# A change to a kernel

A Trainium2 kernel in raw Bass. Each change is traced through the code before it is run; then its result is given, and at the end why.

## The inputs

From the reference program:

~~~python
kernel_name = 'mk_audio_tower_d2_tok_audfeat1024_r4_10583d'
~~~

The reference program's inputs, by name, type and shape:

~~~text
x: float32 [64, 64, 256]
L0_tok_W1: float32 [1024, 256]
L0_tok_b1: float32 [256]
L0_tok_W2: float32 [256, 256]
L0_tok_b2: float32 [256]
L0_attn_w_q: float32 [256, 256]
L0_attn_w_k: float32 [256, 256]
L0_attn_w_v: float32 [256, 256]
L0_attn_w_o: float32 [256, 256]
L0_ffn_w_gate: float32 [256, 8]
L0_ffn_w_expert: float32 [256, 256]
L0_ffn_b_expert: float32 [256]
L1_attn_phazor_real: float32 [256]
L1_attn_phazor_imag: float32 [256]
L1_attn_phazor_init_real: float32 [256]
L1_attn_phazor_init_imag: float32 [256]
L1_attn_last_conv_real: float32 [256]
L1_attn_last_conv_imag: float32 [256]
L1_ffn_Wg: float32 [256, 8]
L1_ffn_W1: float32 [8, 256, 512]
L1_ffn_W2: float32 [8, 256, 512]
L1_ffn_W3: float32 [8, 512, 256]
~~~

## The kernel

This version passes the check below. Parts that the changes do not touch are left out, as marked.

~~~python
from contextlib import ExitStack
import concourse.bass as bass
from concourse import mybir
F32 = mybir.dt.float32
BF16 = mybir.dt.bfloat16
I32 = mybir.dt.int32
ALU = mybir.AluOpType
ACT = mybir.ActivationFunctionType
AX = mybir.AxisListType.X
def audio_tower_kernel(
    nc, x, W1, b1, W2, b2, w_q, w_k, w_v, w_o, w_gate, w_expert, b_expert,
    ph_re, ph_im, pi_re, pi_im, lc_re, lc_im, Wg, M1, M2, M3, out,
):
    P = 128
    B, V, T_IN = x.shape
    DM = W1.shape[1]
    CH = DM // P
    STRIDE = 8
    L = T_IN // STRIDE
    NTOK = B * L
    TILES = NTOK // P
    TS = 4
    STEPS = TILES // TS
    SB = B // STEPS
    SN = TS * P
    BT = P // L
# ... lines 27 to 29 left out
    VW = HD + 1
# ... lines 31 to 33 left out
    HID = M1.shape[2]
# ... lines 35 to 37 left out
    EARLY = 2 * TS
    FIRST = TILES - TS
    FULL_EARLY, FULL = ((2 * n * P - E * (P - 1) + P - 1) // P for n in (EARLY, FIRST))
# ... lines 41 to 47 left out
    HALVED = [FULL + n for n, kind in enumerate(ORDER) if kind == "T"]
# ... lines 49 to 55 left out
    xs = nc.dram_tensor("mixture_rows_in", [NTOK, DM], F32, kind="Internal").ap()
# ... lines 57 to 59 left out
    with ExitStack() as ctx:
        def sb(name, shape, dt=F32):
            return ctx.enter_context(nc.sbuf_tensor(name, shape, dt))
        def sem(name):
            return ctx.enter_context(nc.semaphore(name))
        def part(t, lo, n):
            a = t[:]
            if len(a.shape) > 2:
                a = a.rearrange(" ".join(["p"] + [f"d{i}" for i in range(len(a.shape) - 1)]) + " -> p ("
                                + " ".join(f"d{i}" for i in range(len(a.shape) - 1)) + ")")
            return a[:, lo:lo + n]
# ... lines 71 to 73 left out
        ones_b = sb("ones_b", [P, P], BF16)
# ... lines 75 to 86 left out
        W2s = sb("W2s", [P, CH, DM])
        b1c = sb("b1c", [P, CH])
        WT = sb("WT", [P, CH, 4, DM], BF16)
        WE = sb("WE", [P, CH, DE])
        bias3 = sb("bias3", [P, 2, DM], BF16)
        Wgs = sb("Wgs", [P, CH, E])
        M1s = sb("M1s", [P, E, CH, HID])
        M2s = sb("M2s", [P, E, CH, HID])
# ... lines 95 to 116 left out
        xT3 = sb("xT3", [P, CH * SN])[:]
        RT = sb("RT", [P, CH * SN])[:]
        X4 = [part(m, 0, TS * DM).rearrange("p (t d) -> p t d", t=TS) for m in (Eb, PT, x1, vtok)]
        VX_W = BT * TS * NH * VW
# ... lines 121 to 129 stand in the diff
        Vx = part(M1s, 0, BT * TS * NH * VW).rearrange("p (b t h n) -> p b t h n", b=BT, t=TS, h=NH)
        xT = part(x1, 0, CH * SN).rearrange("p (c n) -> p c n", c=CH)
        wraw = part(KT, 0, 4 * CH * DM).rearrange("p (w n) -> p w n", w=4)
        wter = PT[:].rearrange("p a h k -> p (a h k)").bitcast(BF16).rearrange("p (w c n) -> p w c n", w=4, c=CH)
        uR = [part(ktok, u * CH * SN, CH * SN) for u in range(2)]
        uI = part(qtok, 0, CH * SN)
        ra = part(N3, 0, 8 * TILES * E).rearrange("p (s t e) -> p s t e", s=8, t=TILES)
        biases = part(N3, 0, 2 * DM).rearrange("p (a d) -> p a d", a=2)
# ... lines 138 to 206 left out
        psum = ctx.enter_context(nc.psum_tensor("psum", [P, 8, 512], F32))
        bank = [psum[:, i, :] for i in range(8)]
        def banks(i):
            return psum[:, i:i + 2, :].rearrange("p a b -> p (a b)")
        d_w1, d_w1_rest, d_x0, d_x1, d_w2, d_b, d_att = (
            sem(n) for n in "d_w1 d_w1_rest d_x0 d_x1 d_w2 d_b d_att".split())
        d_we, d_vec, d_moe, d_m3, d_vp = (
            sem(n) for n in "d_we d_vec d_moe d_m3 d_vp".split())
        d_xs = [sem(f"d_xs{i}") for i in range(STEPS)]
        d_fetch0, d_fetch1, d_deliver = (sem(n) for n in "d_fetch0 d_fetch1 d_deliver".split())
        v_spare_free, p_spare_rank, v_spare_hot, p_spare = (
            sem(n) for n in "v_spare_free p_spare_rank v_spare_hot p_spare".split())
        d_rows = [sem(f"d_rows{i}") for i in range(STEPS)]
        v_gate_table, v_gate_slot, p_gate_table = (
            sem(n) for n in "v_gate_table v_gate_slot p_gate_table".split())
        g_const, g_pow, g_input_im, g_turned, v_state_re, v_state_im = (
            sem(n) for n in "g_const g_pow g_input_im g_turned v_state_re v_state_im".split())
        g_decay = sem("g_decay")
        v_tile, v_dst, v_ssm_added = (sem(n) for n in "v_tile v_dst v_ssm_added".split())
        v_chain, v_ask, v_batch_in, v_xq_rows, v_batch_att, v_oq_rows = (
            sem(n) for n in "v_chain v_ask v_batch_in v_xq_rows v_batch_att v_oq_rows".split())
        v_att_added, v_norm2, v_scales, v_qk, v_less_max, v_probsT = (
            sem(n) for n in "v_att_added v_norm2 v_scales v_qk v_less_max v_probsT".split())
        v_att_rows, v_abs_sum, v_ternary, v_ssm_out, v_mask = (
            sem(n) for n in "v_att_rows v_abs_sum v_ternary v_ssm_out v_mask".split())
        v_mask2, v_slot_expert, v_exp, v_gated, v_gate_in = (
            sem(n) for n in "v_mask2 v_slot_expert v_exp v_gated v_gate_in".split())
        v_logit_gap, v_norm3_in, v_norm4_in, v_columns_read, v_hot, v_row, v_src = (
            sem(n) for n in "v_logit_gap v_norm3_in v_norm4_in v_columns_read v_hot v_row v_src".split())
        v_kept, v_ffn_added, v_ranked, v_scan_in = (sem(n) for n in "v_kept v_ffn_added v_ranked v_scan_in".split())
        v_norm1_in, v_att_scale, a_norm1, a_att_quant, a_in_quant, a_norm2 = (
            sem(n) for n in "v_norm1_in v_att_scale a_norm1 a_att_quant a_in_quant a_norm2".split())
        p_abs_sum, p_ternaryT, p_layer1, p_layer2, p_batch_in, p_xqT = (
            sem(n) for n in "p_abs_sum p_ternaryT p_layer1 p_layer2 p_batch_in p_xqT".split())
        p_qkv, p_scores, p_values, p_batch_att, p_oqT, p_proj = (
            sem(n) for n in "p_qkv p_scores p_values p_batch_att p_oqT p_proj".split())
        p_norm2T, p_expert, p_places, p_places2, p_norm3T, p_ssm_rows = (
            sem(n) for n in "p_norm2T p_expert p_places p_places2 p_norm3T p_ssm_rows".split())
        p_norm4T, p_logits, p_slotT, p_up_h, p_up_g, p_actT = (
            sem(n) for n in "p_norm4T p_logits p_slotT p_up_h p_up_g p_actT".split())
        p_down, p_table = (
            sem(n) for n in "p_down p_table".split())
        a_norm3, a_norm4, a_ternaryT, a_pad, a_hidden, a_xqT = (
            sem(n) for n in "a_norm3 a_norm4 a_ternaryT a_pad a_hidden a_xqT".split())
        a_qkv, a_exp, a_oqT, a_norm2T, a_norm3T, a_norm4T = (
            sem(n) for n in "a_qkv a_exp a_oqT a_norm2T a_norm3T a_norm4T".split())
        a_pair_gate, a_gate, a_decay, a_slotT, a_silu, a_actT = (
# ... lines 254 to 261 stand in the diff
                eng.wait_ge(s, n)
        def done(slot, lag):
# ... lines 264 to 272 left out
        LAGS = range(6)
        A_LAG, B_LAG, C_LAG, D_LAG, N_LAG, S_LAG = LAGS
# ... lines 275 to 292 stand in the diff
            sp.dma_start(W2s[:], W2.rearrange("(c p) d -> p c d", p=P)).then_inc(d_w2, 16)
            load_x(1)
            sp.dma_start(WE[:, :, 0:DM], w_expert.rearrange("(c p) d -> p c d", p=P)).then_inc(d_we, 16)
# ... lines 296 to 304 stand in the diff
                sp.wait_ge(a_qkv, TS * (i + 1))
                if i > 0:
                    sp.wait_ge(p_values, BT * i)
                for b in range(BT):
                    for t in range(TS):
# ... lines 310 to 320 stand in the diff
            sp.dma_start(M1s[:], M1.rearrange("e (c p) h -> p e c h", p=P)).then_inc(d_moe, 16)
            for i in range(STEPS):
                sp.wait_ge(a_norm4, TS * (i + 1))
                sp.dma_start(xs_tiles[:, TS * i:TS * (i + 1), :], X4[i]).then_inc(d_xs[i], 16)
                sp.wait_ge(v_ssm_added, i + 1)
                sp.dma_start(out_tiles[:, TS * i:TS * (i + 1), :], H[:, TS * i:TS * (i + 1), :]).then_inc(d_rows[i], 16)
            sp.wait_ge(d_deliver, delivered(SLOTS - 1))
        @block.gpsimd
        def _(pool):
# ... lines 330 to 345 left out
            bm = batch_mean[:].rearrange("p (a b) -> p a b", b=L)
            gp.affine_select(out=bm, in_=bm, compare_op=ALU.is_ge, fill=0.0, base=0,
                             pattern=[[-L, BT], [0, L]], channel_multiplier=1).then_inc(g_const, 1)
            pool.wait_ge(g_const, 16)
            gp.affine_select(out=bm, in_=bm, compare_op=ALU.is_ge, fill=0.0, base=L - 1,
                             pattern=[[L, BT], [0, L]], channel_multiplier=-1).then_inc(g_const, 1)
# ... lines 352 to 362 left out
            def power(dst, src):
                asked[0] += 1
                pool.wait_ge(v_ask, asked[0])
                gp.tensor_tensor(dst, src, mhalf[:, 0:src.shape[-1]], ALU.pow).then_inc(g_pow, 1)
# ... lines 367 to 374 left out
            def turn_re(i):
                uRs = uR[i % 2]
                pool.wait_ge(v_state_re, i + 1)
                gp.tensor_tensor(cbl(uRs), cbl(uRs), table(CT[:, :, 0:L]), ALU.mult).then_inc(g_turned, 1)
            def turn_im(i):
                pool.wait_ge(v_state_im, i + 1)
                gp.tensor_tensor(cbl(uI), cbl(uI), table(ST[:, :, 0:L]), ALU.mult).then_inc(g_turned, 1)
            for slot in range(SLOTS_OF_STEPS):
                iA, iB, iC, iD, iN, iS = (step_of(slot, lag) for lag in LAGS)
# ... lines 384 to 425 left out
            def fetch(j):
# ... lines 427 to 437 left out
                rows = xs[0:(EARLY if j < FULL_EARLY else FIRST) * P, :] if j < FULL else xs
# ... lines 439 to 441 left out
            def deliver(j):
# ... lines 443 to 447 left out
                if j < FULL_EARLY:
                    to = out_rows[0:EARLY * P, :]
                elif j < FULL:
                    to = out_rows[0:FIRST * P, :]
                else:
                    to = out_rows
# ... lines 454 to 472 left out
            for j in range(SLOTS):
                split = j - 1 in HALVED
# ... lines 475 to 486 left out
                if split:
                    deliver_high(j - 1)
                elif j > 0:
                    deliver(j - 1)
            deliver(SLOTS - 1)
        @block.scalar
        def _(act):
# ... lines 494 to 515 stand in the diff
            act.dma_start(b1c[:], b1.rearrange("(c p) -> p c", p=P), allow_slow_non_contiguous=True).then_inc(d_b, 16)
            act.dma_start(biases[:, 0, :], b2.partition_broadcast(P)).then_inc(d_b, 16)
# ... lines 518 to 520 left out
            def exps(i, batches):
                for b in batches:
                    act.wait_ge(v_less_max, BT * i + b + 1)
                    a.activation(Eb[:, b % 2], Eb[:, b % 2], ACT.Exp).then_inc(a_exp, 1)
# ... lines 525 to 532 left out
            def att_columns(i):
                act.wait_ge(p_oqT, i + 1)
                wait(act, p_proj, TS * i)
                a.activation(oqT[:].rearrange("p c n -> p (c n)"), bank[3].bitcast(BF16), ACT.Copy).then_inc(a_oqT, 1)
# ... lines 537 to 547 left out
            def norm2_columns(i):
                act.wait_ge(p_norm2T, i + 1)
                a.activation(xT.rearrange("p c n -> p (c n)"), banks(0), ACT.Copy).then_inc(a_norm2T, 1)
            def expert_rows(i, tiles=range(TS)):
                wait(act, v_ffn_added, i)
                for t in tiles:
                    act.wait_ge(p_expert, TS * i + t + 1)
                    a.activation(EO[:, t, :], bank[6 + t % 2][:, 0:DE], ACT.Copy).then_inc(a_expert, 1)
            def keys_masked(i):
                act.wait_ge(v_qk, i + 1)
                kT = ktok[:, 1, :].rearrange("p (t n k) -> p t n k", t=TS, n=DBLK)
                for h in range(2):
                    r = a.activation(KT[:, :, :, 32 * h:32 * (h + 1)], kT, ACT.Copy, scale=head_mask[:, h:h + 1])
                r.then_inc(a_k_masked, 1)
            for slot in range(SLOTS_OF_STEPS):
                iA, iB, iC, iD, iN, iS = (step_of(slot, lag) for lag in LAGS)
                together = iB is not None and iD is not None
                def embed(i):
                    for k in range(2):
                        act.wait_ge(p_layer2, TS * i + 2 * (k + 1))
# ... lines 568 to 597 stand in the diff
                    act.wait_ge(v_norm1_in, together_of(iB))
                    wait(act, p_expert, TS * done(slot - 1, D_LAG))
                    wait(act, v_xq_rows, iB)
                    for t in range(TS):
                        r = a.activation(x1[:, t, :], H[:, TS * iB + t, :], ACT.Identity, bias=nm1[:, t:t + 1],
# ... lines 603 to 609 left out
                if iC is not None and (together or iA is None):
                    exps(iC, range(0, 2))
                if together:
                    act.wait_ge(v_scales, iB + 1)
# ... lines 614 to 619 stand in the diff
                        a.activation(WT[:, c].rearrange("p w d -> p (w d)"), bank[4 + c].bitcast(BF16), ACT.Copy
                                     ).then_inc(a_ternaryT, 1)
# ... lines 622 to 635 stand in the diff
                    embed(iA)
                if iB is not None:
# ... lines 638 to 642 left out
                    for t in range(TS):
# ... lines 644 to 648 left out
                        a.activation(vtok[:, t, :, 0:HD],
                                     bank[(2, 4)[t % 2]][:, 0:DM].rearrange("p (h d) -> p h d", d=HD),
                                     ACT.Copy, scale=SB1["sw"][:, 2, t:t + 1]).then_inc(a_qkv, 1)
# ... lines 652 to 655 left out
                if iN is not None:
# ... lines 657 to 661 left out
                    a.activation(xT3, banks(0), ACT.Copy).then_inc(a_norm3T, 1)
# ... lines 663 to 673 left out
            def norm4_columns(i):
                act.wait_ge(p_norm4T, i + 1)
                wait(act, p_logits, i)
                a.activation(x4T[i].rearrange("p c n -> p (c n)"), banks(0), ACT.Copy).then_inc(a_norm4T, 1)
            def table_rows(n):
                act.wait_ge(v_hot, n + 1)
                a.activation(tables[n][:, :, :, 1, :], in_slot[n], ACT.Copy, scale=row_p[:, 0:1]).then_inc(a_part, 1)
# ... lines 681 to 722 left out
            def slot_rows(j, u):
                act.wait_ge(p_slotT, j + 1)
                a.activation(xrT[:, u].rearrange("p c n -> p (c n)"), bank[0][:, 0:DM], ACT.Copy).then_inc(a_slotT, 1)
# ... lines 726 to 728 left out
            def slot_act(j, u):
                act.wait_ge(p_actT, j + 1)
                a.activation(actT[:, u].rearrange("p c n -> p (c n)"), bank[4 + u], ACT.Copy).then_inc(a_actT, 1)
# ... lines 732 to 778 left out
        def _(dve):
# ... lines 780 to 788 left out
            def ask(ins):
                asked[0] += 1
# ... lines 791 to 806 stand in the diff
            own()
# ... lines 808 to 820 left out
            own(ln(v.tensor_scalar(wm[:], bank[2][:, 0:4], 1.0 / (DM * DM), 1e-5, ALU.mult, ALU.max)))
# ... lines 822 to 833 stand in the diff
            ln(v.tensor_scalar(t[10], t[9], 0.0, None, ALU.is_equal))
            own()
            ln(v.tensor_tensor(bias_rest, bias_rest, mid, ALU.subtract))
            ln(v.scalar_tensor_tensor(bias3[:], mid, ident[:, 1:2], bias3[:], ALU.mult, ALU.add))
            ln(v.tensor_tensor(t[9], t[9], t[10], ALU.add))
            own()
            v.scalar_tensor_tensor(bias3[:], bias_rest, ident[:, 2:3], bias3[:], ALU.mult, ALU.add).then_inc(v_biases, 1)
# ... lines 841 to 851 left out
            dve.wait_ge(a_weights, 1)
            allw = wraw.rearrange("p w n -> p (w n)")
# ... lines 854 to 870 stand in the diff
                    ln(v.tensor_tensor(q[0], CT[:, :, 1:n + 1], cn, ALU.mult))
                    ln(v.tensor_tensor(q[1], ST[:, :, 1:n + 1], sn, ALU.mult))
                    ln(v.tensor_tensor(q[2], CT[:, :, 1:n + 1], sn, ALU.mult))
                    ln(v.tensor_tensor(q[3], ST[:, :, 1:n + 1], cn, ALU.mult))
                    own()
                    ln(v.tensor_tensor(CT[:, :, n + 1:2 * n + 1], q[0], q[1], ALU.subtract))
# ... lines 877 to 882 stand in the diff
                ln(v.tensor_tensor(q[1], ST[:, :, 0:L], bc(3), ALU.mult))
                ln(v.tensor_tensor(q[2], CT[:, :, 0:L], bc(3), ALU.mult))
                ln(v.tensor_tensor(q[3], ST[:, :, 0:L], bc(2), ALU.mult))
                own()
                ln(v.tensor_tensor(Wr[:], q[0], q[1], ALU.add))
                ln(v.tensor_tensor(Wi[:], q[3], q[2], ALU.subtract))
                own()
                c1, s1 = CT[:, :, 1:2], ST[:, :, 1:2]
                ln(v.tensor_tensor(one(t[14]), one(vec[:, 4, :]), c1, ALU.mult))
                ln(v.tensor_tensor(one(t[15]), one(vec[:, 5, :]), s1, ALU.mult))
                ln(v.tensor_tensor(one(t[16]), one(vec[:, 4, :]), s1, ALU.mult))
                ln(v.tensor_tensor(one(t[17]), one(vec[:, 5, :]), c1, ALU.mult))
                own()
                ln(v.tensor_tensor(t[14], t[14], t[15], ALU.subtract))
                ln(v.tensor_tensor(t[16], t[16], t[17], ALU.add))
                own()
                dve.wait_ge(a_decay, 1)
                ln(v.tensor_tensor(t[18], t[14], t[4], ALU.mult))
                ln(v.scalar_tensor_tensor(t[19], t[16], -1.0, t[4], ALU.mult, ALU.mult))
# ... lines 902 to 936 left out
            def less_max(i, b, found):
# ... lines 938 to 942 left out
                v.tensor_tensor(Eb[:, b % 2], score_rows(b), m, ALU.subtract).then_inc(v_less_max, 1)
# ... lines 944 to 1098 left out
            def att_quant(i):
                dve.wait_ge(a_att_quant, i + 1)
                wait(dve, p_oqT, i)
                v.tensor_scalar(oq[:], O[i % 2][:], MAGIC, 127.0, ALU.subtract, ALU.min).then_inc(v_oq_rows, 1)
# ... lines 1103 to 1135 left out
            def att_rows(i):
                dve.wait_ge(p_values, BT * (i + 1))
                wait(dve, p_norm2T, i - 1)
                HB = NH // 4
                rows = [bank[2 + k][:, 0:HB * TS * VW].rearrange("p (h t n) -> p h t n", h=HB, t=TS)
# ... lines 1141 to 1149 left out
            for slot in range(SLOTS_OF_STEPS):
                iA, iB, iC, iD, iN, iS = (step_of(slot, lag) for lag in LAGS)
                if iD is not None:
                    Oi = O[iD % 2]
                if iB is not None:
# ... lines 1155 to 1161 stand in the diff
                        own()
                        v.tensor_tensor(SB1["bs"][:, 0, :], SB1["bs"][:, 1, :], SB1["rstd"][:], ALU.mult
# ... lines 1164 to 1180 left out
                if iB is not None:
# ... lines 1182 to 1193 left out
                    if not together:
                        dve.wait_ge(v_scales, iB + 1)
                        for t_ in range(TS):
                            ln(v.tensor_scalar(x1[:, t_, :], x1[:, t_, :], SB1["s"][:, t_:t_ + 1], MAGIC,
                                               ALU.mult, ALU.add))
# ... lines 1199 to 1204 stand in the diff
                    v.tensor_scalar(xq[:], x1[:], MAGIC, 127.0, ALU.subtract, ALU.min).then_inc(v_xq_rows, 1)
                if iN is not None:
# ... lines 1207 to 1211 left out
                    state_re(iS)
                if iC is not None:
# ... lines 1214 to 1233 stand in the diff
                    att_added(iD)
                if iS is not None:
                    state_im(iS)
                if iC is not None and iA is None:
# ... lines 1238 to 1241 left out
                if iD is not None:
                    att_norm2(iD)
# ... lines 1244 to 1249 stand in the diff
                    state_turn(0)
                    state_re(1)
# ... lines 1252 to 1254 left out
            eb = lambda a_, n_: a_.rearrange("p (a e) -> p a e", a=1).to_broadcast([P, n_, E])
            kt = lambda a_, n_: a_.rearrange("p k (t a) -> p k t a", a=1).to_broadcast([P, 2, a_.shape[2], n_])
# ... lines 1257 to 1272 left out
            def next_best(lo, n):
# ... lines 1274 to 1279 left out
                v.tensor_tensor(rs[:, 3, ts], rs[:, 2, ts], rs[:, 0, ts], ALU.subtract).then_inc(v_logit_gap, 1)
# ... lines 1281 to 1285 left out
            def first_slots(counts, n, ts):
# ... lines 1287 to 1321 left out
                rows = row_in_slot(0, n)
# ... lines 1323 to 1645 left out
        def _(pe):
            mm = nc.tensor.matmul
            tr = nc.tensor.transpose
# ... lines 1649 to 1679 stand in the diff
                        mm(z, h1T[:, c, P * t:P * (t + 1)], W2s[:, c, :], start=(c == 0), stop=False)
                    mm(z, ones_b[:], bias3[:, 0, :], start=False, stop=True).then_inc(p_layer2, 1)
# ... lines 1682 to 1782 left out
            def batch_mean_in(i, slot):
                pe.wait_ge(v_batch_in, i + 1)
                wait(pe, v_att_rows, done(slot - 1, C_LAG))
                mm(bank[2][:, 0:TS], batch_mean[:], SB1["bs"][:, 0, :], start=True, stop=True).then_inc(p_batch_in, 1)
# ... lines 1787 to 1795 left out
            def qkv(i, slot):
# ... lines 1797 to 1802 left out
                for t in range(TS):
                    wait(pe, a_qkv, TS * i + t - 1)
                    for c in range(CH):
                        mm(bank[(3, 5)[t % 2]], xqT[:, c, P * t:P * (t + 1)],
                           WT[:, c, 0:2, :].rearrange("p w d -> p (w d)"), start=(c == 0), stop=(c == CH - 1))
                    for c in range(CH):
                        last = mm(bank[(2, 4)[t % 2]][:, 0:DM], xqT[:, c, P * t:P * (t + 1)],
                                  WT[:, c, 2, :], start=(c == 0), stop=(c == CH - 1))
                    last.then_inc(p_qkv, 1)
# ... lines 1812 to 1822 stand in the diff
                for w in range(4):
                    for o in range(CH):
# ... lines 1825 to 1865 stand in the diff
            values(1, 3, range(0, BT))
# ... lines 1867 to 1876 left out
            for slot in range(STEPS, SLOTS_OF_STEPS):
                iA, iB, iC, iD, iN, iS = (step_of(slot, lag) for lag in LAGS)
# ... lines 1879 to 2125 left out
    for i, (shape, dtype) in enumerate(_OUTS):
# ... lines 2127 to 2132 left out
~~~

## The check

Each version is built for the chip and then run in the instruction-level simulator with its race detector on. The run must end, and the outputs must be finite and agree with the reference within bounds. A version can fail by a data race, a semaphore race, a deadlock, NaN or inf, wrong values, a read of memory that it has not written, or a refusal by the build. The simulator fills memory that was never written with NaN and refuses most reads of bytes that still belong to an earlier tile.

## Change 1, to the kernel above

~~~diff
--- before.py
+++ after.py
@@ -121,9 +121,14 @@
         W1s = part(M1s, VX_W, STRIDE * DM).rearrange("p (r d) -> p r d", r=STRIDE)
         h1T = part(M1s, VX_W + STRIDE * DM, CH * SN).rearrange("p (c n) -> p c n", c=CH)
         xin = part(M3s, 0, 2 * SB * T_IN).rearrange("p (u b t) -> p u b t", u=2, b=SB)
-        xr = part(M2s, 0, 2 * STRIDE * SN).rearrange("p (u r b l) -> p u r b l", u=2, r=STRIDE, b=SB)
-        xin_r = xin.rearrange("p u b (l r) -> p u r b l", r=STRIDE)
-        RH = 3
+        HALF = SN // 2
+        Q = STRIDE // 2
+        KINDS = 3
+        xr = part(M2s, 0, 2 * KINDS * Q * HALF).rearrange("p (u k q n) -> p u k q n", u=2, k=KINDS, q=Q)
+        W1sum = part(M2s, 2 * KINDS * Q * HALF, Q * DM).rearrange("p (q d) -> p q d", q=Q)
+        odd_part = part(M2s, 2 * KINDS * Q * HALF + Q * DM, CH * HALF).rearrange("p (c n) -> p c n", c=CH)
+        xin_m = xin.rearrange("p u b (m e r) -> p u e r b m", e=2, r=STRIDE)
+        NEXT, ODD, LAST = range(KINDS)
         spare_probs = part(M1s, VX_W + STRIDE * DM + CH * SN, NH * 32).rearrange("p (h k) -> p h k", k=32)
         def probs_of(i, b):
             return (PT[:, 0], PT[:, 1], spare_probs, Eb[:, 0])[b] if i < 2 else PT[:, b % 2]
@@ -254,8 +259,10 @@
             sem(n) for n in "a_pair_gate a_gate a_decay a_slotT a_silu a_actT".split())
         a_slot_out, a_embed, a_expert, a_k_masked, a_part = (
             sem(n) for n in "a_slot_out a_embed a_expert a_k_masked a_part".split())
-        a_sorted, v_biases, a_plane, v_plane, v_weight_scale, a_weights = (
-            sem(n) for n in "a_sorted v_biases a_plane v_plane v_weight_scale a_weights".split())
+        a_sorted, v_biases, v_plane, v_weight_scale, a_weights = (
+            sem(n) for n in "a_sorted v_biases v_plane v_weight_scale a_weights".split())
+        v_w1_sum, p_odd, a_odd, v_hidden = (
+            sem(n) for n in "v_w1_sum p_odd a_odd v_hidden".split())
         block = ctx.enter_context(nc.Block())
         def wait(eng, s, n):
             if n > 0:
@@ -275,18 +282,18 @@
         SLOTS_OF_STEPS = STEPS + C_LAG
         @block.sync
         def _(sp):
-            w1_v = W1.rearrange("(v s r) d -> s v r d", s=2, r=STRIDE)
+            w1_v = W1.rearrange("(v s k q) d -> s k v q d", s=2, k=2, q=Q)
             xv = x.rearrange("b v t -> v b t")
             def load_x(i):
                 s_x = (d_x0, d_x1)[i % 2]
                 sp.dma_start(xin[0:64, i % 2], xv[:, SB * i:SB * (i + 1), :]).then_inc(s_x, 16)
-                sp.dma_start(xin[64:128, i % 2, :, 0:T_IN - STRIDE],
-                             xv[:, SB * i:SB * (i + 1), STRIDE:T_IN]).then_inc(s_x, 16)
+                sp.dma_start(xin[64:128, i % 2, :, 0:T_IN - Q],
+                             xv[:, SB * i:SB * (i + 1), Q:T_IN]).then_inc(s_x, 16)
             sp.dma_start(xin[0:64, 0], xv[:, 0:SB, :]).then_inc(d_x0, 16)
             for s in range(2):
-                sp.dma_start(W1s[64 * s:64 * s + 64, RH:STRIDE], w1_v[s][:, RH:STRIDE]).then_inc(d_w1, 16)
-            for s in range(2):
-                sp.dma_start(W1s[64 * s:64 * s + 64, 0:RH], w1_v[s][:, 0:RH]).then_inc(d_w1_rest, 16)
+                for k in range(2):
+                    sp.dma_start(W1s[64 * k:64 * k + 64, Q * s:Q * (s + 1)], w1_v[s, k]
+                                 ).then_inc((d_w1, d_w1_rest)[s], 16)
             for n, w in enumerate((w_q, w_k, w_v, w_o)):
                 sp.dma_start(wraw[:, n, :].rearrange("p (c i) -> p c i", c=CH),
                              w.rearrange("(c p) i -> p c i", p=P)).then_inc(d_att, 16)
@@ -296,9 +303,8 @@
             sp.dma_start(WE[:, :, DM:], w_gate.rearrange("(c p) d -> p c d", p=P)).then_inc(d_we, 16)
             sp.dma_start(Wgs[:], Wg.rearrange("(c p) d -> p c d", p=P)).then_inc(d_we, 16)
             for i in range(2, STEPS):
-                sp.wait_ge(a_plane, RH)
-                wait(sp, a_sorted, i - 2)
-                sp.wait_ge(v_plane, (STRIDE - RH) * (i - 1))
+                sp.wait_ge(a_sorted, i - 1)
+                sp.wait_ge(v_plane, 2 * (i - 1))
                 load_x(i)
             sp.wait_ge(g_const, 19)
             for i in range(STEPS):
@@ -310,11 +316,11 @@
                         sp.dma_start(Vx[32 * t:32 * t + 32, b, t].rearrange("k h n -> k (h n)"),
                                      vtok[32 * b:32 * b + 32, t].rearrange("k h n -> k (h n)")).then_inc(d_vp, 16)
                 if i == 2:
-                    sp.wait_ge(p_layer1, CH * STEPS)
+                    sp.wait_ge(v_hidden, CH * STEPS)
                     sp.dma_start(M2s[:], M2.rearrange("e (c p) h -> p e c h", p=P)).then_inc(d_moe, 16)
                 if i == 3:
-                    sp.wait_ge(a_sorted, STEPS - 1)
-                    sp.wait_ge(v_plane, (STRIDE - RH) * STEPS)
+                    sp.wait_ge(a_sorted, STEPS)
+                    sp.wait_ge(v_plane, 2 * STEPS)
                     sp.dma_start(M3s[:], M3.rearrange("e (c p) d -> p e c d", p=P)).then_inc(d_m3, 16)
             sp.wait_ge(p_values, BT * STEPS)
             sp.wait_ge(p_layer2, TS * STEPS)
@@ -494,22 +500,19 @@
             a = nc.scalar
             def pad(i):
                 act.wait_ge((d_x0, d_x1)[i % 2], 32 * ((i + 1) // 2) + (16 if i % 2 == 0 else 0))
-                a.activation(xin[64:128, i % 2, :, T_IN - STRIDE:T_IN],
-                             xin[64:128, i % 2, :, T_IN - STRIDE - 1:T_IN - STRIDE].to_broadcast([64, SB, STRIDE]),
-                             ACT.Copy).then_inc(a_pad, 1)
+                a.activation(xin[64:128, i % 2, :, T_IN - 1:T_IN], xin[64:128, i % 2, :, T_IN - Q - 1:T_IN - Q], ACT.Copy
+                             ).then_inc(a_pad, 1)
             def sort_first():
                 act.wait_ge(d_x0, 16)
-                a.activation(xr[64:128, 0, :, :, L - 1],
-                             xin[0:64, 0, :, T_IN - 1:T_IN].rearrange("p b (r t) -> p r b t", r=1)
-                             .to_broadcast([64, STRIDE, SB, 1]).rearrange("p r b t -> p r (b t)"),
-                             ACT.Copy).then_inc(a_pad, 1)
-                for r in range(RH):
-                    a.activation(xr[0:64, 0, r], xin_r[0:64, 0, r], ACT.Copy)
-                    a.activation(xr[64:128, 0, r, :, 0:L - 1], xin_r[0:64, 0, r, :, 1:L], ACT.Copy).then_inc(a_plane, 1)
+                for k in range(2):
+                    r = a.activation(xr[64 * k:64 * k + 64, 0, ODD].rearrange("p q (b m) -> p q b m", b=SB),
+                                     xin_m[0:64, 0, 1, Q * k:Q * (k + 1)], ACT.Copy)
+                r.then_inc(a_sorted, 1)
             def sort_x(i):
-                act.wait_ge(a_pad, i + 1)
+                act.wait_ge(a_pad, i)
                 wait(act, p_layer1, CH * (i - 1))
-                a.activation(xr[:, i % 2, 0:RH], xin_r[:, i % 2, 0:RH], ACT.Copy).then_inc(a_sorted, 1)
+                a.activation(xr[:, i % 2, ODD].rearrange("p q (b m) -> p q b m", b=SB), xin_m[:, i % 2, 1, 0:Q], ACT.Copy
+                             ).then_inc(a_sorted, 1)
             for n, v in enumerate((ph_re, ph_im, pi_re, pi_im, lc_re, lc_im)):
                 act.dma_start(vec[:, n, :], v.rearrange("(c p) -> p c", p=P),
                               allow_slow_non_contiguous=True).then_inc(d_vec, 16)
@@ -568,30 +571,38 @@
                         r = a.activation(H[:, TS * i + 2 * k:TS * i + 2 * k + 2, :].rearrange("p t d -> p (t d)"),
                                          bank[6 + k], ACT.Copy)
                     r.then_inc(a_embed, 1)
+                def odd(c):
+                    act.wait_ge(p_odd, CH * iA + c + 1)
+                    z = bank[c][:, 0:HALF] if iA == 0 else bank[7][:, HALF * c:HALF * (c + 1)]
+                    a.activation(odd_part[:, c, :], z, ACT.Identity, bias=b1c[:, c:c + 1]).then_inc(a_odd, 1)
                 def hidden(c):
-                    act.wait_ge(p_layer1, CH * iA + c + 1)
-                    wait(act, p_layer2, TS * iA)
-                    a.activation(h1T[:, c, :], bank[6 + c], ACT.Relu, bias=b1c[:, c:c + 1]).then_inc(a_hidden, 1)
+                    act.wait_ge(v_hidden, CH * iA + c + 1)
+                    a.activation(h1T[:, c, :], h1T[:, c, :], ACT.Relu).then_inc(a_hidden, 1)
                 if iA == 0:
+                    odd(0)
                     hidden(0)
+                    odd(1)
+                    hidden(1)
                     act.wait_ge(v_weight_scale, 1)
                     for w in range(4):
                         r = a.activation(wraw[:, w, :], wraw[:, w, :], ACT.Copy, bias=MAGIC, scale=wmi[:, w:w + 1])
                     r.then_inc(a_weights, 1)
                     act.wait_ge(v_exp, 1)
                     a.activation(sv[:, 4, :], sv[:, 5, :], ACT.Exp, scale=-1.0).then_inc(a_decay, 1)
-                    hidden(1)
+                    embed(0)
                     pad(1)
-                    embed(0)
                     sort_x(1)
                 elif iA is not None:
+                    for c in range(CH):
+                        odd(c)
                     if iA + 1 < STEPS:
                         pad(iA + 1)
                     if iC is not None and not together:
                         exps(iC, range(0, 2))
-                    hidden(0)
                     if iA + 1 < STEPS:
                         sort_x(iA + 1)
+                    if iC is None:
+                        hidden(0)
                 if iN is not None and not (iN <= 1):
                     gate_exp(iN)
                 if together:
@@ -614,6 +625,8 @@
                     for t in range(TS):
                         r = a.activation(x1[:, t, :], x1[:, t, :], ACT.Copy, bias=MAGIC, scale=SB1["s"][:, t:t + 1])
                     r.then_inc(a_in_quant, 1)
+                if iA == STEPS - 1:
+                    hidden(0)
                 if iA == 0:
                     for c in range(CH):
                         act.wait_ge(p_ternaryT, c + 1)
@@ -622,14 +635,16 @@
                 if iD is not None:
                     att_columns(iD)
                 if iA == STEPS - 1:
+                    exps(iC, range(2, BT))
                     hidden(1)
-                    exps(iC, range(2, BT))
                 if iB is not None:
                     act.wait_ge(p_xqT, iB + 1)
                     wait(act, p_qkv, TS * iB)
                     a.activation(xqT[:].rearrange("p c n -> p (c n)"), bank[4].bitcast(BF16), ACT.Copy).then_inc(a_xqT, 1)
                 if iC is not None and iA == STEPS - 2:
                     exps(iC, range(2, BT))
+                if iA == STEPS - 2:
+                    hidden(0)
                 if iA is not None and 0 < iA < STEPS - 1:
                     hidden(1)
                 if iA is not None and iC is not None:
@@ -791,16 +806,43 @@
                 ins.then_inc(v_ask, 1)
             def answered(later=0):
                 dve.wait_ge(g_pow, asked[0] - later)
+            def bm(z):
+                return z.rearrange("p q (b m) -> p q b m", b=SB)
+            def next_of(out, even, odd):
+                v.tensor_tensor(bm(out), even, odd, ALU.subtract).then_inc(v_plane, 1)
+            def last_of(out, even, odd, end):
+                m = HALF // SB - 1
+                v.tensor_tensor(bm(out)[:, :, :, 0:m], even[:, :, :, 1:], odd[:, :, :, 0:m], ALU.subtract)
+                return v.tensor_tensor(bm(out)[:, :, :, m],
+                                       end.rearrange("p (a b) t -> p a (b t)", a=1).to_broadcast([end.shape[0], Q, SB]),
+                                       odd[:, :, :, m], ALU.subtract)
             def sort_first():
                 dve.wait_ge(d_x0, 16)
-                for r in range(RH, STRIDE):
-                    v.tensor_copy(xr[0:64, 0, r], xin_r[0:64, 0, r])
-                    v.tensor_copy(xr[64:128, 0, r, :, 0:L - 1], xin_r[0:64, 0, r, :, 1:L]).then_inc(v_plane, 1)
-            def sort_x(i, lo=RH, hi=STRIDE):
-                dve.wait_ge(a_pad, i + 1)
+                even, odd = ([xin_m[0:64, 0, e, Q * k:Q * (k + 1)] for k in range(2)] for e in range(2))
+                to = [xr[64 * k:64 * k + 64, 0] for k in range(2)]
+                v.tensor_tensor(bm(to[0][:, NEXT]), even[0], odd[0], ALU.subtract)
+                next_of(to[1][:, NEXT], even[1], odd[1])
+                for k in range(2):
+                    r = last_of(to[k][:, LAST], even[k], odd[k], xin[0:64, 0, :, T_IN - 1:T_IN])
+                r.then_inc(v_plane, 1)
+                dve.wait_ge(d_w1, 32)
+                dve.wait_ge(d_w1_rest, 32)
+                v.tensor_tensor(W1sum, W1s[:, 0:Q], W1s[:, Q:2 * Q], ALU.add).then_inc(v_w1_sum, 1)
+            def sort_next(i):
+                dve.wait_ge(a_pad, i)
                 wait(dve, p_layer1, CH * (i - 1))
-                for r in range(lo, hi):
-                    v.tensor_copy(xr[:, i % 2, r], xin_r[:, i % 2, r]).then_inc(v_plane, 1)
+                next_of(xr[:, i % 2, NEXT], xin_m[:, i % 2, 0, 0:Q], xin_m[:, i % 2, 1, 0:Q])
+            def sort_last(i):
+                last_of(xr[:, i % 2, LAST], xin_m[:, i % 2, 0, 0:Q], xin_m[:, i % 2, 1, 0:Q],
+                        xin[:, i % 2, :, T_IN - 1:T_IN]).then_inc(v_plane, 1)
+            def hidden_sum(i, c):
+                dve.wait_ge(a_odd, CH * i + c + 1)
+                dve.wait_ge(p_layer1, CH * i + c + 1)
+                wait(dve, p_layer2, TS * i)
+                v.tensor_tensor(h1T[:, c, :].rearrange("p (n e) -> p e n", e=2),
+                                bank[6 + c].rearrange("p (e n) -> p e n", e=2),
+                                odd_part[:, c, :].rearrange("p (a n) -> p a n", a=1).to_broadcast([P, 2, HALF]),
+                                ALU.add).then_inc(v_hidden, 1)
             sort_first()
             dve.wait_ge(g_const, 16)
             ln(v.tensor_reduce(head_sum[:], ident[:].rearrange("p (b d) -> p b d", d=HD), AX, ALU.add))
@@ -822,12 +864,14 @@
             v.reciprocal(wmi[:], wm[:]).then_inc(v_weight_scale, 1)
             dve.wait_ge(d_b, 48)
             hi, mid = bias_part[:, 0], bias_part[:, 1]
+            hidden_sum(0, 0)
             ln(v.tensor_copy(hi, biases))
             ln(v.tensor_tensor(t[7], t[7], pr, ALU.max))
             ln(v.tensor_tensor(t[8], t[8], pim, ALU.max))
             own()
             ln(v.tensor_tensor(bias_rest, biases, hi, ALU.subtract))
             ln(v.tensor_tensor(t[9], t[7], t[8], ALU.max))
+            hidden_sum(0, 1)
             own()
             ln(v.tensor_copy(mid, bias_rest))
             ln(v.tensor_scalar(bias3[:], hi, ident[:, 0:1], None, ALU.mult))
@@ -854,17 +898,17 @@
             ln(v.tensor_scalar(allw, allw, MAGIC, 1.0, ALU.subtract, ALU.min))
             own()
             v.tensor_scalar(wter.rearrange("p w c n -> p (w c n)"), allw, -1.0, None, ALU.max).then_inc(v_ternary, 1)
-            sort_x(1, RH, STRIDE - 1)
             one = lambda a_: a_.rearrange("p (c a) -> p c a", a=1)
-            def ssm_tables():
+            def ssm_first_tables():
                 answered()
                 ln(v.memset(CT[:, :, 0:1], 1.0))
                 ln(v.memset(ST[:, :, 0:1], 0.0))
                 ln(v.tensor_tensor(CT[:, :, 1:2], one(t[12]), one(t[3]), ALU.mult))
                 ln(v.tensor_tensor(ST[:, :, 1:2], one(t[13]), one(t[3]), ALU.mult))
                 own()
-                n = 1
-                while n < L:
+                table_powers(1, L // 4)
+            def table_powers(n, end):
+                while n < end:
                     cn = CT[:, :, n:n + 1].to_broadcast([P, CH, n])
                     sn = ST[:, :, n:n + 1].to_broadcast([P, CH, n])
                     q = [tmpT[:, k, :, 0:n] for k in range(4)]
@@ -877,6 +921,8 @@
                     ln(v.tensor_tensor(ST[:, :, n + 1:2 * n + 1], q[2], q[3], ALU.add))
                     own()
                     n *= 2
+            def ssm_tables():
+                table_powers(L // 4, L)
                 q = [tmpT[:, k] for k in range(4)]
                 bc = lambda k: one(vec[:, k, :]).to_broadcast([P, CH, L])
                 ln(v.tensor_tensor(q[0], CT[:, :, 0:L], bc(2), ALU.mult))
@@ -1155,7 +1201,8 @@
                     if iB < 2:
                         in_stats(iB)
                     if iB == 0:
-                        sort_x(1, STRIDE - 1, STRIDE)
+                        sort_next(1)
+                        sort_last(1)
                     def batch_var():
                         answered()
                         ln(v.tensor_tensor(SB1["bs"][:, 1, :], SB1["mv"][:, :, 1], SB1["rstd"][:], ALU.mult))
@@ -1199,6 +1246,8 @@
                         own()
                 if together:
                     att_quant(iD)
+                    if iA == STEPS - 1:
+                        hidden_sum(iA, 0)
                     dve.wait_ge(a_in_quant, together_of(iB))
                 if iB is not None:
                     wait(dve, p_xqT, iB)
@@ -1214,20 +1263,26 @@
                     turn(iC, 0)
                     turn(iC, 1)
                     minus_max_pair(iC, 2)
-                if iA is not None and iC is not None and iA + 1 < STEPS:
-                    sort_x(iA + 1, RH, RH + 2)
+                if iA == STEPS - 2:
+                    hidden_sum(iA, 0)
+                    sort_next(iA + 1)
                     turn(iC, 2)
                     turn(iC, 3)
-                    sort_x(iA + 1, RH + 2, STRIDE)
-                elif iA is not None and 0 < iA < STEPS - 1:
-                    sort_x(iA + 1)
+                    hidden_sum(iA, 1)
+                    sort_last(iA + 1)
+                elif iA == 1:
+                    hidden_sum(iA, 0)
+                    sort_next(iA + 1)
+                    hidden_sum(iA, 1)
+                    sort_last(iA + 1)
                 if iB == 0:
-                    ssm_tables()
+                    ssm_first_tables()
                 if iN is not None:
                     answered()
                     minus_mean(SE, v_norm3_in)
                 values_first = iA is not None and iC is not None
                 if iA == STEPS - 1:
+                    hidden_sum(iA, 1)
                     turn(iC, 2)
                     turn(iC, 3)
                 if iD is not None:
@@ -1244,6 +1299,8 @@
                 if values_first:
                     att_stats(iC)
                     in_stats(iB + 1)
+                if iB == 1:
+                    ssm_tables()
                 if iB is not None:
                     qk_turned(iB)
                 if iC == STEPS - 1:
@@ -1649,31 +1706,64 @@
             def keep_busy(n, z):
                 for _ in range(n):
                     mm(z, ident_b[:], bias3[:].rearrange("p a d -> p (a d)"), start=True, stop=True)
-            def layer1(i, c, lo=0, hi=STRIDE):
-                if c == 0 and lo == 0:
-                    if i == 0:
-                        pe.wait_ge(d_w1, 32)
-                        pe.wait_ge(a_pad, 1)
+            def layer1_first():
+                x = xr[:, 0]
+                pe.wait_ge(d_w1, 32)
+                pe.wait_ge(v_plane, 1)
+                for c in range(CH):
+                    for q in range(Q):
+                        mm(bank[6 + c][:, 0:HALF], W1s[:, q, P * c:P * (c + 1)], x[:, NEXT, q, :],
+                           start=(q == 0), stop=(q == Q - 1))
+                pe.wait_ge(d_w1_rest, 32)
+                pe.wait_ge(v_plane, 2)
+                for c in range(CH):
+                    for q in range(Q):
+                        last = mm(bank[6 + c][:, HALF:SN], W1s[:, Q + q, P * c:P * (c + 1)], x[:, LAST, q, :],
+                                  start=(q == 0), stop=(q == Q - 1))
+                    last.then_inc(p_layer1, 1)
+            def layer1_first_odd(c):
+                pe.wait_ge(a_sorted, 1)
+                pe.wait_ge(v_w1_sum, 1)
+                for q in range(Q):
+                    last = mm(bank[c][:, 0:HALF], W1sum[:, q, P * c:P * (c + 1)], xr[:, 0, ODD, q, :],
+                              start=(q == 0), stop=(q == Q - 1))
+                last.then_inc(p_odd, 1)
+            def layer1(i, lo, hi=KINDS * CH * Q):
+                if lo == 0:
                     wait(pe, a_embed, i)
-                order = list(range(RH, STRIDE)) + list(range(RH))
-                for n, r in list(enumerate(order))[lo:hi]:
-                    if c == 0 and r >= RH:
-                        pe.wait_ge(v_plane, (STRIDE - RH) * i + r - RH + 1)
-                    elif c == 0 and i == 0:
-                        pe.wait_ge(d_w1_rest, 32)
-                        pe.wait_ge(a_plane, r + 1)
-                    elif c == 0 and r == 0:
-                        pe.wait_ge(a_sorted, i)
-                    last = mm(bank[6 + c], W1s[:, r, P * c:P * (c + 1)],
-                              xr[:, i % 2, r].rearrange("p b l -> p (b l)"),
-                              start=(n == 0), stop=(n == STRIDE - 1))
-                if hi == STRIDE:
-                    last.then_inc(p_layer1, 1)
+                    pe.wait_ge(a_sorted, i + 1)
+                for n in range(lo, hi):
+                    c, q = n // Q % CH, n % Q
+                    if n < CH * Q:
+                        last = mm(bank[7][:, HALF * c:HALF * (c + 1)], W1sum[:, q, P * c:P * (c + 1)],
+                                  xr[:, i % 2, ODD, q, :], start=(q == 0), stop=(q == Q - 1))
+                        if q == Q - 1:
+                            last.then_inc(p_odd, 1)
+                        continue
+                    c, e = divmod(n // Q - CH, 2)
+                    if q == 0 and c == 0:
+                        pe.wait_ge(v_plane, 2 * i + 1 + e)
+                    if q == 0 and c == 1 and e == 0:
+                        pe.wait_ge(a_odd, CH * (i + 1))
+                    last = mm(bank[6 + c][:, HALF * e:HALF * (e + 1)], W1s[:, Q * e + q, P * c:P * (c + 1)],
+                              xr[:, i % 2, (NEXT, LAST)[e], q, :], start=(q == 0), stop=(q == Q - 1))
+                    if q == Q - 1 and e == 1:
+                        last.then_inc(p_layer1, 1)
             def layer2(i):
                 pe.wait_ge(a_hidden, CH * (i + 1))
                 if i == 0:
                     pe.wait_ge(d_w2, 16)
-                    pe.wait_ge(v_biases, 1)
+                    for h in range(2):
+                        rows = (h, h + 2)
+                        z = [bank[6 + t // 2][:, DM * (t % 2):DM * (t % 2 + 1)] for t in rows]
+                        for n, t in enumerate(rows):
+                            for c in range(CH):
+                                mm(z[n], h1T[:, c, P * t:P * (t + 1)], W2s[:, c, :], start=(c == 0), stop=False)
+                        pe.wait_ge(v_biases, 1)
+                        for n, t in enumerate(rows):
+                            last = mm(z[n], ones_b[:], bias3[:, 0, :], start=False, stop=True)
+                    last.then_inc(p_layer2, TS)
+                    return
                 for t in range(TS):
                     z = bank[6 + t // 2][:, DM * (t % 2):DM * (t % 2 + 1)]
                     for c in range(CH):
@@ -1812,11 +1902,11 @@
             pe.wait_ge(g_const, 19)
             for _ in range(52):
                 mm(bank[2][:, 0:96], ones_b[:], ones_b[:, 0:96], start=True, stop=True)
-            layer1(0, 0)
-            layer1(0, 1, 0, 2)
+            layer1_first()
+            layer1_first_odd(0)
             pe.wait_ge(v_abs_sum, 1)
             mm(bank[2][:, 0:4], ones[:], wsum[:], start=True, stop=True).then_inc(p_abs_sum, 1)
-            layer1(0, 1, 2)
+            layer1_first_odd(1)
             layer2(0)
             pe.wait_ge(v_ternary, 1)
             for c in range(CH):
@@ -1825,41 +1915,40 @@
                         last = tr(bank[4 + c].bitcast(BF16)[:, DM * w + P * o:DM * w + P * (o + 1)],
                                   wter[:, w, o, P * c:P * (c + 1)], ident_b[:])
                 last.then_inc(p_ternaryT, 1)
-            layer1(1, 0, 0, 5)
+            layer1(1, 0, 8)
             batch_mean_in(0, 1)
-            layer1(1, 0, 5)
-            layer1(1, 1, 0, 4)
+            layer1(1, 8, 22)
             in_columns(0)
-            layer1(1, 1, 4)
+            layer1(1, 22)
             qkv(0, 1)
             layer2(1)
-            layer1(2, 0, 0, 3)
+            layer1(2, 0, 6)
             scores(0, 2, range(0, 2))
-            layer1(2, 0, 3, 6)
+            layer1(2, 6, 12)
             batch_mean_in(1, 2)
-            layer1(2, 0, 6)
+            layer1(2, 12, 14)
             scores(0, 2, range(2, BT))
-            layer1(2, 1, 0, 2)
+            layer1(2, 14, 18)
             in_columns(1)
-            layer1(2, 1, 2)
+            layer1(2, 18)
             values(0, 2, range(0, BT))
             layer2(2)
             qkv(1, 2)
-            layer1(3, 0, 0, 5)
+            layer1(3, 0, 9)
             pe.wait_ge(v_att_rows, 1)
             pe.wait_ge(a_qkv, TS * 2)
             att_mean(0)
-            layer1(3, 0, 5)
+            layer1(3, 9, 14)
             scores(1, 3, range(0, 2))
-            layer1(3, 1, 0, 2)
+            layer1(3, 14, 17)
             batch_mean_in(2, 3)
-            layer1(3, 1, 2, 5)
+            layer1(3, 17, 21)
             scores(1, 3, range(2, BT))
-            layer1(3, 1, 5, 7)
+            layer1(3, 21, 23)
             att_columns(0)
-            layer1(3, 1, 7)
+            layer1(3, 23)
             in_columns(2)
-            pe.wait_ge(a_hidden, CH * STEPS)
+            pe.wait_ge(v_hidden, CH * STEPS)
             att_proj(0)
             pe.wait_ge(v_less_max, BT * 2)
             keep_busy(3, bank[0])
~~~

### Trace

1. Diff in order.
- Views: `xr` becomes [2, 3 kinds, Q, HALF] in `M2s`; `W1sum` and `odd_part` are new in `M2s`; `xin_m` replaces `xin_r`.
- Semaphores: `a_plane` goes; `v_w1_sum`, `p_odd`, `a_odd`, `v_hidden` come.
- SP: the W1 layout, the shift by Q, and the waits before `load_x`, M2 and M3 change.
- ACT: `pad`, `sort_first`, `sort_x`, new `odd`, `hidden` now in place on `h1T`, calls moved.
- DVE: differences into `xr`, `W1sum`, `hidden_sum`, ssm tables split in two.
- PE: `layer1_first`, `layer1_first_odd`, `layer1` in 24 matmuls, `layer2(0)` reordered, bank 0/1 odd products at step 0 and bank 7 later, new call ranges.

2. Is the algebra right? With X the 8-sample blocks, ODD gives (W0+W1)·X[2m+1]. NEXT gives W0·(X[2m]−X[2m+1]); the sum is W0·X[2m]+W1·X[2m+1], the even token. LAST gives W1·(X[2m+2]−X[2m+1]); the sum is W0·X[2m+1]+W1·X[2m+2], the odd token. `hidden_sum` writes `"p (n e) -> p e n"`, token 2n+e. Upper partitions hold x shifted by 4, and W1s rows 64k+v hold r=4k+q. The edge uses `T_IN - 1`, which `pad` fills on the upper half. Correct.

3. Space in `M2s`: with CH=2, DM=256, SN=512, L=32, Q=4, HALF=256, the total is 2·3·4·256 + 1024 + 512 = 7680 elements, against 2·8·512 = 8192 before. It shrinks.

4. Loads. `d_w1` gets 2×16 for s=0 and `d_w1_rest` 2×16 for s=1; the waits of 32 match. `d_x0`: 16, then 48 after `load_x(2)`; `pad(2)` waits 48. `load_x(2)` waits `a_sorted` 1 and `v_plane` 2; `load_x(3)` waits 2 and 4. `v_plane` rises by two per step and PE waits `2*i+1+e`. Consistent. M3 waits for 4 and 8, all sorting done.

5. Could new xr planes overwrite ones PE still reads? `sort_x(2)` waits `p_layer1` 2, which comes before the odd matmuls of step 0. ACT itself has already waited `p_odd` 2 in `odd(1)`, so that closes. DVE writes only NEXT and LAST, whose matmuls precede `p_layer1`.

6. Could `odd_part` be overwritten early? `odd(c)` of step i follows ACT's `hidden(c)` of step i−1, which waited `v_hidden`. `h1T`: `hidden_sum` has `wait(dve, p_layer2, TS * i)`, and `layer2` waits `a_hidden`. M2's load waits `v_hidden` 8, behind every read of `xr`, `W1sum` and `odd_part`. Closed.

7. Operands. The subtractions have inputs starting on the same partition, so the quadrant hazard of two SBUF inputs does not arise. `hidden_sum` has one PSUM input and one SBUF input. `layer2(0)` interleaves rows 0 and 2, in banks 6 and 7, then rows 1 and 3; no two open groups share a bank. `then_inc(p_layer2, TS)` adds 4 at once, meeting `embed(0)`'s waits of 2 and 4.

8. Deadlock at step 0: ACT runs odd(0), hidden(0), odd(1), hidden(1). DVE's `hidden_sum(0, 0)` needs `a_odd` 1; `hidden_sum(0, 1)` needs `a_odd` 2, and PE's second odd product waits only `v_abs_sum`, between products. No cycle. Slot 1: ACT `hidden(0)` waits DVE's `hidden_sum(1, 0)`, which needs `p_layer1` 3, at n=15, before `in_columns(0)`. Slot 2: `hidden_sum(2, 0)` needs n=15 in the range 14..18, after both `scores` calls. Slot 3: `hidden_sum(3, 0)` precedes DVE's `a_in_quant` wait and ACT's `hidden(0)` follows that increment. The printed lines show no cycle; helper waits inside `scores` and `in_columns` are left out.

9. PSUM banks at step 0: odd products lie in `bank[c]`, banks 0 and 1, so ACT's read of bank 0 does not meet PE's write of bank 1. NEXT and LAST share bank 6+c, but `p_layer1` rises only after LAST. Clean.

10. PSUM bank 7 from step 1 on: can ACT read it while PE writes it? For n=0..3, c=0, PE writes `bank[7][:, 0:256]` and the q=3 matmul increments `p_odd` to 3 for i=1. For n=4..7, c=1, PE writes `bank[7][:, 256:512]`. Before n=4 there is no wait: the waits in the loop are `v_plane` at c=0 of the later part and `a_odd` before n=16.

11. The ACT side: `odd(0)` at iA=1 runs `act.wait_ge(p_odd, CH * iA + c + 1)`, that is 3, then reads `bank[7][:, 0:256]`. So the ACT read is released after n=3, while n=4..7 write the other half of the same bank on all 128 partitions. The Trainium skill's PSUM page states that two engines on one bank and quadrant at once raise PSUM_COLLISION even with disjoint columns, and that the guard must be by bank and quadrant.

12. Does something else hold ACT back until n=7? At slot 1, `odd(0)` comes after the two WT copies of slot 0, which wait `p_ternaryT`; those do not wait for `p_odd` 4. Per-c order puts `odd(0)` before `odd(1)`, so the wait for 4 comes after the read. `layer1(1, 0, 8)` issues all eight back to back.

13. The middle and last trips repeat it: in `layer1(2, 0, 6)`, n=4,5 follow at once while `p_odd` 5 frees ACT; in `layer1(3, 0, 9)` all eight go together with `p_odd` 7. The `a_odd` wait before n=16 guards only the later use of bank 7, by NEXT and LAST for c=1. The suspicion stands: three trips, each with an unordered ACT read and PE write in bank 7.

14. Weighing: algebra, counts and reuse of buffers close. The fault is the bank 7 sharing, where ACT reads c=0's half with nothing ordering PE's c=1 matmuls against it. The bytes are disjoint, so values alone may not show it; a bank-level conflict check would. First met at step 1, the forecast is a race of the PSUM bank kind.

Verdict before the run: it fails with a data race (chance of passing: 30 in 100).

### Result

The version failed with a data race.

~~~text
PsumBankConflict: PSUM bank conflict (core 0): Activation READ(psum) and the earlier PE WRITE(psum) both use PSUM bank 7, partitions 0-31, and nothing orders them: the earlier instruction is PE instruction #113 and engine Activation is only synchronized with PE instructions through #109.
Prior Instruction I-3146 :  PE Matmult out=[dt.float32@psum_set+3840:[[4096, 128], [1, 256]]] in=[dt.float32@M2s_set+4864:[[8192, 128], [1, 256]], dt.float32@M2s_set+7040:[[8192, 128], [1, 128]]] start_tensor_calc=False stop_tensor_calc=True tile_size=(128, 128) tile_position=(0, 0)  update:S[p_odd]++1
Current Instruction I-686 : ACT Activation wait:S[p_odd]>=3 out=[dt.float32@M2s_set+7168:[[8192, 128], [1, 256]]] in=[dt.float32@psum_set+3584:[[4096, 128], [1, 256]], dt.float32@b1c_set:[[2, 128], [1, 1]], 1, 0] func=ActivationFunctionType.Identity  update:S[a_odd]++1
~~~

## Trying a fix

Steps 10 to 13 found it: bank 7 starts at 3584, the ACT read released by `p_odd` >= 3; the PE write at 3840 is its second half. PE #109 is n=3 and #113 is n=7, four matmuls later. Mending `odd`'s wait covers all three later trips; step 0 has separate banks.

~~~diff
--- before.py
+++ after.py
@@ -573,5 +573,5 @@
                     r.then_inc(a_embed, 1)
                 def odd(c):
-                    act.wait_ge(p_odd, CH * iA + c + 1)
+                    act.wait_ge(p_odd, c + 1 if iA == 0 else CH * (iA + 1))
                     z = bank[c][:, 0:HALF] if iA == 0 else bank[7][:, HALF * c:HALF * (c + 1)]
                     a.activation(odd_part[:, c, :], z, ACT.Identity, bias=b1c[:, c:c + 1]).then_inc(a_odd, 1)
~~~

From step 1 on, ACT first reads bank 7 after n=7, and PE's next write there, n=16, waits for both `a_odd` increments. No cycle is added: ACT's very next instruction, `odd(1)`, already waited for the same count, and n=4..15 wait for neither `odd`. The space totals stay. The remaining risk is a fault hidden so far, likely in the split ssm tables or the moved `hidden` calls, whose surroundings are partly left out. Chance of passing: 77 in 100.

The patched version passed the check.

The pass confirms that the later wait orders ACT's reads of bank 7 after PE's c=1 products, and that no further fault shows in the simulator; the patched version was not run on a chip. The patch cures the fault. It gives up the overlap of `odd(0)` with n=4 to 7. Separate banks for the two halves, as step 0 has in `bank[c]`, would be another place to mend.

## Why change 1 failed

The rule is on the Trainium skill's PSUM page: two engines are kept apart by bank and quadrant, so disjoint columns do not help. Before the change each `c` had its own bank, `bank[6 + c]`, and its `p_layer1` increment came with the last matmul into it. A chip would be harmed if the accesses overlap, which is likely but was not run: the page reports error 1004 and mostly wrong data for a colliding reader.

The trace in hindsight. Step 11 decided it, with step 10's missing wait and step 12's test of earlier ACT waits. Step 13's values 5 and 7 for the later trips recount correctly, though the run stopped at the first.

Step 8 has false words: it says that the second odd product "waits only `v_abs_sum`, between products". `layer1_first_odd(1)` also waits `a_sorted` 1 and `v_w1_sum` 1. Both were already met by `layer1_first_odd(0)`, so its finding of no cycle there stands.

Step 8 left the helper waits in `scores` and `in_columns` open. The patched version's pass settles the algebra, space and deadlock doubts for the simulator.

To carry over. When a change packs two matmul results into halves of one PSUM bank and signals each half separately, check that the other engine's read of the first half is ordered against the writes of the second half in the same bank and quadrants. Either the reader waits for those writes, as in the patch, or the writer waits for the read before it starts them; a wait for the reader's own columns alone does neither.
